# A change to a kernel

A Trainium2 kernel in raw Bass. Each change is traced through the code before it is run; then its result is given, and at the end why.

## The inputs

From the reference program:

~~~python
kernel_name = 'mk_macaron_d1_jaxref_r8_033e99'
~~~

The reference program's inputs, by name, type and shape:

~~~text
L0_attn_x: float32 [4, 1024, 128]
L0_attn_norm1_w: float32 [128]
L0_attn_in_proj_w: float32 [548, 128]
L0_attn_conv_w: float32 [288, 4]
L0_attn_conv_b: float32 [288]
L0_attn_A_log: float32 [4, 16]
L0_attn_dt_bias: float32 [4]
L0_attn_D: float32 [4]
L0_attn_out_proj_w: float32 [128, 256]
L0_attn_norm2_w: float32 [128]
L0_attn_gate_w: float32 [352, 128]
L0_attn_up_w: float32 [352, 128]
L0_attn_down_w: float32 [128, 352]
L0_ffn_sw1: float32 [128, 256]
L0_ffn_sw2: float32 [128, 256]
L0_ffn_sw3: float32 [256, 128]
L0_ffn_ew1: float32 [8, 128, 256]
L0_ffn_ew2: float32 [8, 128, 256]
L0_ffn_ew3: float32 [8, 256, 128]
L0_ffn_rw: float32 [128, 8]
L0_ffn_rb: float32 [8]
~~~

## The kernel

This version passes the check below. Parts that the changes do not touch are left out, as marked.

~~~python
import numpy as np
import concourse.bass as bass
from concourse import mybir
from contextlib import ExitStack
F32 = mybir.dt.float32
F32R = mybir.dt.float32r
U32 = mybir.dt.uint32
I16 = mybir.dt.int16
BF16 = mybir.dt.bfloat16
ALU = mybir.AluOpType
ACT = mybir.ActivationFunctionType
P = 128
TOK = 4096
BT = 512
NB = TOK // BT
TT = BT // P
HID = 256
NE = 8
WIDE = 2 * P
NT = 2 * TOK // WIDE + NE - 1
STRIDE = TOK + WIDE
DUMMY = NE * STRIDE
ROW = P + 2
# ... lines 24 to 33 stand in the diff
SEQ = TOK // NSEQ
SQ = SEQ // BT
DI = 256
NH = 4
DH = DI // NH
DS = 16
TAPS = 4
CH = 32
CT = P // CH
CB = BT // CH
FF = 352
FC = 3
RMS_EPS = 1e-6
IN_COLS = 2 * DI + 2 * DS + NH
ROUND = 1.5 * 2 ** 23
TWO_PI = 6.283185
LARGEST = 5e34
C_NORM1, C_NORM2, C_CONVB, C_CONVBC, C_ALOG, C_DTB, C_D, C_OFFC, C_OFFB, C_TAPBC = 0, 1, 2, 4, 5, 6, 7, 9, 10, 11
NCOL = 15
ARENA = 9219
class Steps:
    def __init__(self, eng, sem, per, turn):
        self.eng, self.sem, self.per, self.turn, self.k = eng, sem, per, turn, 0
    def step(self, instruction):
        self.k += 1
        instruction.then_inc(self.sem, 1)
    def settle(self):
        self.eng.wait_ge(self.sem, self.turn * self.per + self.k)
    def close(self):
        assert self.k == self.per, (self.k, self.per)
class Own:
    def __init__(self, eng, sem):
        self.eng, self.sem, self.k = eng, sem, 0
    def step(self, instruction):
        self.k += 1
        instruction.then_inc(self.sem, 1)
    def settle(self):
        self.eng.wait_ge(self.sem, self.k)
def macaron(nc, A, out):
    ctx = ExitStack()
    with ctx:
# ... lines 75 to 177 left out
        w_down = sb("w_down", [P, FC, P])
# ... lines 179 to 231 left out
        hf = part(1, [P, FC, BT])
# ... lines 233 to 270 left out
        logits_read = sem("logits_read")
# ... lines 272 to 277 left out
        rank_read = sem("rank_read")
# ... lines 279 to 310 left out
        (amv_ready, arstd_ready, zn_ready, zt_ps_ready, zt_ready, bc_ps_ready, dt_ps_ready, silu_bc_done,
         bct_ps_ready, bc_n2_ready, bc_norm_ready, bcn_ready, rep_ps_ready, softplus_parts, dt_ready, theta_ready,
         inv_ready, decay_args_ready, decays_ready, angle_in_ready, turns_ready, phase_c_ready, phase_b_ready,
         sine_c_done, sine_b_done, cf_ready, cfs_ready, bf_ready, cfx_ready, tm_ps_ready, tm_ready, gram_ps_ready,
         gram_ready, ds_ps_ready, state_ready, o_ps_ready, y_ready, mix_ps_ready, hmv_ready, hr_ready, hn_ready,
         hnt_ps_ready, hnt_ready, gate_ps_ready, up_ps_ready, silu_g_done, hf_ready, ffn_ps_ready, mixer_done,
# ... lines 317 to 324 left out
        u_ps_ready, z_ps_ready, silu_u_done, silu_z_done = ([sem(f"m_{n}{k}") for k in range(2)] for n in ("u_ps", "z_ps", "silu_u", "silu_z"))
        (bc_raw_ready, bc_conv_ready, bc_rep_ready, logs_ready, h_added, rep_c_read, rep_b_read, mix_read) = (
            sem("m_" + n) for n in ("bc_raw", "bc_conv", "bc_rep", "logs", "h_added", "rep_c_read", "rep_b_read", "mix_read"))
        def xt_slot(turn):
            return xt_at[turn % 4 if turn < NB + AHEAD else turn % 2]
# ... lines 330 to 332 left out
        def after(eng, semaphore, value):
            if not (isinstance(value, int) and value <= 0):
                eng.wait_ge(semaphore, value)
        def do(work, block, *which):
            if block:
                work(*block, *which)
        def early(block):
            return block if block and SQ * block[0] + block[1] < EARLY else None
# ... lines 341 to 355 left out
        def _(sp):
# ... lines 357 to 388 left out
            for call in range(2):
# ... lines 390 to 397 left out
                sp.wait_ge(b_ps_ready, 2 * (NB, NB + AHEAD)[call])
# ... lines 399 to 446 left out
        def pool_mixer(pool, ffn_own):
# ... lines 448 to 516 left out
                pool.wait_ge(decays_ready, 3 * n + 3)
                pool.tensor_tensor(cfs[:, q, :].rearrange("p (t j c) -> p t j c", t=TT, j=CT),
                                   t6[q].rearrange("p (t j c) -> p t j c", t=TT, j=CT),
                                   to_chunk.broadcast_to([P, TT, CT, CH]), ALU.mult).then_inc(cfs_ready, 1)
            def gated_output(b, q, i):
                n = SQ * b + q
                at = slice(2 * i * P, 2 * (i + 1) * P)
                pool.wait_ge(oy_ready, 2 * n + i + 1)
                pool.wait_ge(silu_z_done[0], n + 1)
                pool.wait_ge(silu_z_done[1], n + 1)
                pool.tensor_tensor(zs[:, q, :, at], zs[:, q, :, at], us[:, q, :, at], ALU.mult).then_inc(y_ready, 1)
            def tail(b, q):
                pool.wait_ge(hmv_ready, SQ * b + q + 1)
                pool.tensor_tensor(hsm[:, 2, :], hsm[:, 1, :], minus_half[:, 0, :], ALU.pow).then_inc(hr_ready, 1)
            def h_norm(b, q):
                n = SQ * b + q
                pool.wait_ge(hr_ready, n + 1)
                after(pool, hnt_ps_ready, n)
                for t in range(TT):
                    r = pool.tensor_scalar(hn[:, t, :], hb[:, t, :], hsm[:, 2, t:t + 1], None, ALU.mult)
                r.then_inc(hn_ready, 1)
            def h_add(b, q):
                n = SQ * b + q
                pool.wait_ge(hmv_ready, n + 1)
                at = slice(n * TT, (n + 1) * TT)
                pool.tensor_tensor(x[:, at, :], x[:, at, :], hb, ALU.add).then_inc(h_added, 1)
            def dt_sum(b, q):
                n = SQ * b + q
                pool.wait_ge(softplus_parts, n + 1)
                pool.tensor_tensor(t1[q], t0[q], t1[q], ALU.add).then_inc(dt_ready, 1)
            def angle_in(b, q):
                pool.wait_ge(inv_ready, SQ * b + q + 1)
                pool.tensor_tensor(t2[q], t2[q], t4[q], ALU.mult).then_inc(angle_in_ready, 1)
            def route_rstd(b, q):
                n = SQ * b + q
                if n == 0:
                    pool_rows_again(pool)
                pool_rstd(pool, ffn_own, NB + n)
            def route_scatter(b, q, k):
                pool_scatter(pool, NB + SQ * b + q, (2 * k, 2 * k + 1))
            def body(at):
# ... lines 558 to 566 stand in the diff
                do(c_relative, at(-4))
# ... lines 568 to 577 stand in the diff
            pool.iota(iota[:, :], pattern=[[0, TT], [1, NE]], base=0, channel_multiplier=0,
                      allow_small_or_imprecise_dtypes=True).then_inc(route_const, 1)
            pool.iota(rows[:, :, P + 1].rearrange("p (n t) -> p n t", t=TT), pattern=[[2 * BT, NB], [2, TT]], base=0, channel_multiplier=2 * TT,
                      allow_small_or_imprecise_dtypes=True).then_inc(route_const, 1)
            pool.iota(region[:, :], pattern=[[STRIDE, NE]], base=0, channel_multiplier=0,
                      allow_small_or_imprecise_dtypes=True).then_inc(route_const, 1)
            pool.iota(base[:, 0, :], pattern=[[STRIDE, NE]], base=0, channel_multiplier=0,
                      allow_small_or_imprecise_dtypes=True).then_inc(route_const, 1)
            pool.iota(tile_iota[:, :], pattern=[[1, NT]], base=0, channel_multiplier=0,
                      allow_small_or_imprecise_dtypes=True).then_inc(route_const, 1)
            pool.iota(tile_row[:, :], pattern=[[WIDE, NT]], base=0, channel_multiplier=0,
                      allow_small_or_imprecise_dtypes=True).then_inc(route_const, 1)
            pool.memset(fill[:, :, 0:P], 0.0).then_inc(route_const, 1)
            pool.memset(fill[:, :, P:P + 1], -1.0).then_inc(route_const, 1)
            pool.memset(fill[:, :, P + 1:P + 2], float(4 * TOK)).then_inc(route_const, 1)
            pool.memset(ones[:, :], 1.0).then_inc(rank_const, 1)
            pool.memset(earlier[:, :], 1.0).then_inc(rank_const, 1)
            pool.wait_ge(rank_const, 2)
            pool.affine_select(out=earlier[:, :], in_=earlier[:, :], compare_op=ALU.is_gt, fill=0.0, base=0,
                               pattern=[[1, P]], channel_multiplier=-1).then_inc(rank_const, 1)
        def pool_rstd(pool, own, turn, blocks=1):
            at = slice(turn % NB, turn % NB + blocks)
            pool.wait_ge(mv_ready, turn + blocks)
            own.step(pool.tensor_scalar(var_eps[:, at, :], mv[:, at, :, 1], LN_EPS, None, ALU.add))
            own.settle()
            pool.tensor_tensor(rstd[:, at, :], var_eps[:, at, :], minus_half[:, 0:blocks, :], ALU.pow).then_inc(rstd_ready, blocks)
        def pool_scatter(pool, turn, which=range(2 * TT)):
            n = turn % NB
            pool.wait_ge(pos_ready, turn + 1)
            for i in which:
                if NB <= turn < NB + PACED and i % 2 == 0:
                    pool.wait_ge(scattered, 16 * (turn * 2 * TT + i))
                pool.indirect_dma_start(xs, bass.IndirectOffsetOnAxis(pos[:, n, i:i + 1], 0),
                                        rows[:, n * TT + i % TT, :], None).then_inc(scattered, 16)
        def pool_rows_again(pool):
            pool.wait_ge(combined, NB)
            pool.iota(rows[:, :, P + 1].rearrange("p (n t) -> p n t", t=TT), pattern=[[2 * BT, NB], [2, TT]], base=0, channel_multiplier=2 * TT,
                      allow_small_or_imprecise_dtypes=True).then_inc(tokens_again, 1)
        def pool_answers(pool, call, p):
            pair = call * NT + p
            pool.wait_ge(dest_ready, pair + 1)
# ... lines 619 to 624 left out
        def pool_ffn(pool, own, call):
# ... lines 626 to 637 left out
            else:
                for n in range(EARLY, NB):
# ... lines 640 to 659 left out
        def act_mixer(act):
# ... lines 661 to 702 left out
            def silu_z(b, q, k):
# ... lines 704 to 706 left out
                act.activation(zs[:, q, k, :], pb["z"][k], ACT.Silu).then_inc(silu_z_done[k], 1)
# ... lines 708 to 771 left out
            def tm_copy(b, q, k):
# ... lines 773 to 776 left out
                act.activation(tm[:, k % 2, :], pb["tm"][k][:, 0:DI + P], ACT.Copy).then_inc(tm_ready, 1)
            def hnt_copy(b, q):
                n = SQ * b + q
                act.wait_ge(hnt_ps_ready, n + 1)
                after(act, up_ps_ready, FC * n)
                act.activation(hnt, pb["hnt"], ACT.Copy, scale=col[:, C_NORM2:C_NORM2 + 1]).then_inc(hnt_ready, 1)
            def silu_gate(b, q, c):
                n = SQ * b + q
                rows = slice(0, min(P, FF - c * P))
                act.wait_ge(gate_ps_ready, FC * n + c + 1)
# ... lines 787 to 805 left out
            def body(at):
# ... lines 807 to 830 left out
                do(route_copy, early(at(-9)))
# ... lines 832 to 847 left out
        def act_xt(act, turn):
            act.wait_ge(xt_ps_ready, turn + 1)
            if turn >= NB + AHEAD:
# ... lines 851 to 878 left out
            if p >= 2:
                act.wait_ge(hid_e_done, turn - 1)
            act.activation(silu_a[:, p % 2, :], ps_pair[p % 2][:, 0, :], ACT.Silu).then_inc(silu_e_done, 1)
        def act_finish(act, n):
            act.wait_ge(block_in[n], 16 * 3)
            for t in range(TT):
                second = y_in[1][:, n, t, P:2 * P]
                r = act.activation(second, second, ACT.Copy, scale=share[:, 1, n * TT + t:n * TT + t + 1])
            r.then_inc(second_scaled, 1)
        def act_ffn(act):
            act_xt(act, 0)
            act_xt(act, 1)
            act.wait_ge(shared_in, 48)
            act.activation(w_shared_down[:, :, :], w_shared_down[:, :, :], ACT.Copy, scale=0.5).then_inc(shared_down_ready, 1)
            for n in range(NB + 1):
                if n:
                    act_silu(act, n - 1, 0)
                if n + 2 < NB:
                    act_xt(act, n + 2)
                if n:
                    act_silu(act, n - 1, 1)
                if n < NB:
                    act_w_hi(act, n)
            act_mixer_const(act)
            act_experts(act, 0)
        def act_ffn_again(act):
            act_xt(act, NB)
            act_xt(act, NB + 1)
            for n in range(AHEAD):
                act_silu(act, NB + n, 0)
                if EARLY + n < NB:
                    act_route_xt(act, EARLY + n, ps_t)
                act_silu(act, NB + n, 1)
                if n + 2 < AHEAD:
                    act_xt(act, NB + n + 2)
            act_experts(act, 1)
        def act_late(act):
            act_xt(act, NB + AHEAD)
            act_xt(act, NB + AHEAD + 1)
            for n in range(AHEAD, NB):
                act_silu(act, NB + n, 0)
# ... lines 920 to 928 stand in the diff
            which = which_table(mybir.EngineType.Activation, 0)
            act_choose(act, call, 0, which)
            act_choose(act, call, 1, which)
            act_tanh(act, call)
            act_split(act, call, 0)
            act_split(act, call, 1)
            for p in range(-1, NT):
                if p + 1 < NT:
                    act_silu_e(act, call, p + 1)
                if p + 3 < NT:
                    act_split(act, call, p + 3)
                if 2 <= p + 3 < NT:
                    if (p + 3) % GROUP == 0:
                        which += which_table(mybir.EngineType.Activation, p + 3)
                    act_choose(act, call, p + 3, which)
        @block.scalar
        def _(act):
            act_ffn(act)
            act.wait_ge(mixer_const, MIXER_CONST)
            act_mixer(act)
            act_ffn_again(act)
            act_late(act)
        def dve_mixer_const(dve):
            dve.wait_ge(conv_in, 32)
            for k in range(TAPS):
                r = dve.tensor_tensor(w_tap[:, k, :], taps_in[:, k, 0:DI], columns_in[:, DI:2 * DI], ALU.mult)
            r.then_inc(mixer_const_dve, 1)
        def dve_mixer(dve, combine, ffn_own):
            own = Own(dve, own_dve_front)
            def step(instruction):
                own.step(instruction)
                own.settle()
            def chunks(t):
                return t.rearrange("p (c n) -> p c n", c=CB)
            def tile_chunks(t):
                return t.rearrange("p (t j c) -> p t j c", t=TT, j=CT)
            def flat(small):
                return small[:, :, :].rearrange("p t j -> p (t j)")
            def spread(small):
                return small.rearrange("p (c a) -> p c a", a=1).broadcast_to([P, CB, CH])
# ... lines 969 to 1107 left out
            def mixed(b, q):
# ... lines 1109 to 1111 left out
                dve.tensor_tensor(hb, hb, pb["mix"].rearrange("p (t d) -> p t d", t=TT), ALU.add).then_inc(mix_read, 1)
                dve.wait_ge(mix_read, n + 1)
# ... lines 1114 to 1117 left out
                for t in range(TT):
                    r = dve.bn_aggr(hmv[:, t, :], hstats[:, t, :])
                step(r)
                step(dve.tensor_tensor(hsm[:, 0, :], hmv[:, :, 0], hmv[:, :, 0], ALU.mult))
                dve.scalar_tensor_tensor(hsm[:, 1, :], hsm[:, 0, :], RMS_EPS, hmv[:, :, 1], ALU.add, ALU.add).then_inc(hmv_ready, 1)
            def ffn_hidden(b, q, c):
                n = SQ * b + q
                rows = slice(0, min(P, FF - c * P))
                dve.wait_ge(up_ps_ready, FC * n + c + 1)
                dve.wait_ge(silu_g_done, FC * n + c + 1)
                dve.tensor_tensor(hf[rows, c, :], hf[rows, c, :], pb["up"][c][rows], ALU.mult).then_inc(hf_ready, 1)
            def ffn_add(b, q):
                n = SQ * b + q
                dve.wait_ge(ffn_ps_ready, n + 1)
                dve.wait_ge(h_added, n + 1)
                dve.tensor_tensor(x_block(b, q), x_block(b, q), pb["down"].rearrange("p (t d) -> p t d", t=TT),
                                  ALU.add).then_inc(mixer_done, 1)
            def route_stats(b, q):
                n = SQ * b + q
                dve.wait_ge(mixer_done, n + 1)
                dve_stats(dve, ffn_own, NB + n)
            def route_rows(b, q):
                dve_norm(dve, NB + SQ * b + q)
            def route_choice(b, q):
                dve_route(dve, ffn_own, NB + SQ * b + q, pb["rl"])
            def route_places(b, q):
                dve_places(dve, ffn_own, NB + SQ * b + q, pb["rk"])
            def body(at):
                do(b_between, at(-4))
                do(route_stats, at(-7))
                do(ffn_hidden, at(-6), 0)
                do(ffn_hidden, at(-6), 1)
                do(mixed, at(-5))
                do(ffn_hidden, at(-6), 2)
                do(state_update, at(-5), 3)
                do(stats_of, at(3))
                do(route_rows, not_last(at(-7)))
                do(gram_copy, at(-4), 0)
                do(bc_squares, at(-3))
                do(gram_copy, at(-4), 1)
                do(combined_block, at(4))
# ... lines 1159 to 1172 stand in the diff
                do(log_sums, at(-2))
                do(c_features, at(-3))
                do(b_features, at(-3))
                do(b_diagonal, at(-3))
            dve.wait_ge(mixer_const, MIXER_CONST)
            in_order(body)
        def dve_w_lo(dve, e):
            dve.wait_ge(w_hi_ready, e + 1)
            dve.tensor_tensor(up_lo[:, e, :], w_raw[:, e, :], up_hi[:, e, :].bitcast(F32), ALU.subtract).then_inc(w_lo_ready, 1)
        def block_tiles(n):
            return slice(n * TT, (n + 1) * TT)
        def dve_stats(dve, own, turn):
            for t in range(TT):
                r = dve.bn_stats(stats[:, turn % NB, t, :], x[:, turn % NB * TT + t, :])
            own.step(r)
            own.settle()
            for t in range(TT):
                r = dve.bn_aggr(mv[:, turn % NB, t, :], stats[:, turn % NB, t, :])
            r.then_inc(mv_ready, 1)
        def dve_norm(dve, turn):
            dve.wait_ge(mv_ready, turn + 1)
            dve.wait_ge(rstd_ready, turn + 1)
            if turn == NB:
                dve.wait_ge(tokens_again, 1)
            for t in range(TT):
                at = turn % NB * TT + t
                r = dve.tensor_scalar(rows[:, at, 0:P], x[:, at, :], mv[:, turn % NB, t, 0:1], rstd[:, turn % NB, t:t + 1],
                                      ALU.subtract, ALU.mult)
            r.then_inc(rows_ready, 1)
        def dve_route(dve, own, turn, answers=ps_r):
            n = turn % NB
            dve.wait_ge(logits_ps_ready, turn + 1)
            dve.tensor_tensor(logits[:, :, :], answers[:, 0:TT * NE].rearrange("p (t e) -> p t e", t=TT),
                              rb[:, :].rearrange("p (a e) -> p a e", a=1).broadcast_to([P, TT, NE]),
                              ALU.add).then_inc(logits_read, 1)
            dve.wait_ge(logits_read, turn + 1)
            for t in range(TT):
                r = dve.max(top[:, t, :], logits[:, t, :])
            own.step(r)
            own.settle()
            for t in range(TT):
# ... lines 1214 to 1228 left out
        def dve_places(dve, own, turn, answers=ps_k):
# ... lines 1230 to 1234 left out
            dve.tensor_tensor(base[:, n + 1, :], base[:, n, :], answers[:, TT * NE:TT * NE + NE], ALU.add).then_inc(rank_read, 1)
# ... lines 1236 to 1242 left out
        def dve_tiles(dve, own, call):
            dve.wait_ge(rank_read, NB * (call + 1))
# ... lines 1245 to 1330 left out
        def dve_ffn(dve, own):
            def arrived(n):
                dve.wait_ge(block_in[n], 16)
            arrived(0)
            dve_stats(dve, own, 0)
            dve_norm(dve, 0)
            arrived(1)
            dve_stats(dve, own, 1)
            dve.wait_ge(small_in, 32)
            dve.wait_ge(route_const, ROUTE_CONST)
            dve_route(dve, own, 0)
            dve_norm(dve, 1)
            dve_places(dve, own, 0)
            for m in (2, 3):
                arrived(m)
                dve_stats(dve, own, m)
            dve_route(dve, own, 1)
            arrived(4)
            dve_stats(dve, own, 4)
            dve_places(dve, own, 1)
            for m in range(5, NB):
                arrived(m)
                dve_stats(dve, own, m)
            dve_norm(dve, 2)
            dve_w_lo(dve, 0)
            for n in range(1, NB + 2):
                if n + 2 < NB:
                    dve_norm(dve, n + 2)
                if n + 1 < NB:
                    dve_route(dve, own, n + 1)
                if n <= NB:
                    dve_hid(dve, n - 1, 0)
                if n + 1 < NB:
                    dve_places(dve, own, n + 1)
                if n + 2 == NB:
                    dve_tiles(dve, own, 0)
                if n <= NB:
                    dve_hid(dve, n - 1, 1)
                if n >= 2:
                    dve_shared(dve, n - 2)
                if n < NB:
                    dve_w_lo(dve, n)
            dve_mixer_const(dve)
# ... lines 1374 to 1379 stand in the diff
                if 1 <= n <= NB - EARLY:
# ... lines 1381 to 1388 stand in the diff
                    dve_route(dve, own, NB + EARLY + n)
                if n == NB - EARLY:
                    dve_tiles(dve, own, 1)
            dve_experts(dve, own, 1)
        def dve_late(dve, n):
            for k in range(2):
                if n < NB:
                    dve_hid(dve, NB + n, k)
            if n > AHEAD:
                dve_shared(dve, NB + n - 1)
        def dve_experts(dve, own, call):
            dve.wait_ge(which_ready, call + 1)
            which = which_table(mybir.EngineType.DVE, 0)
            dve.wait_ge(w_lo_ready, NE)
            dve_choose(dve, call, 0, which)
            dve_choose(dve, call, 1, which)
            dve_gates(dve, own, call)
            dve_split(dve, call, 0)
            dve_split(dve, call, 1)
            for p in range(-1, NT):
                if p + 1 < NT:
                    dve_hid_e(dve, call, p + 1)
                if p >= 0:
                    dve_answer(dve, call, p)
                if p + 3 < NT:
                    dve_split(dve, call, p + 3)
                if 2 <= p + 3 < NT:
                    if (p + 3) % GROUP == 0:
                        which += which_table(mybir.EngineType.DVE, p + 3)
                    dve_choose(dve, call, p + 3, which)
            own.settle()
        @block.vector
        def _(dve):
            own = Own(dve, own_dve)
# ... lines 1423 to 1432 stand in the diff
            pe.wait_ge(mixer_const_dve, 1)
            pe.wait_ge(mixer_const_act, 2)
            pe.wait_ge(wm_in, 96)
        def pe_mixer(pe):
            def transposes(target, source):
                for t in range(TT):
                    r = pe.transpose(target[:, t * P:(t + 1) * P], source(t), ident[:, :])
                return r
            def projected(target, weights, taps):
                for k in range(taps):
                    shift = k if taps > 1 else TAPS - 1
                    r = pe.matmul(target, weights(k), zt[:, shift:shift + BT], start=(k == 0), stop=(k == taps - 1))
                return r
            def z_features(b, q):
                n = SQ * b + q
                pe.wait_ge(zn_ready, n + 1)
                after(pe, zt_ready, 2 * (n - 1) + 2)
                after(pe, gram_ready, TT * (n - 2) + 1)
                transposes(pb["zt"], lambda t: zn[:, t, :]).then_inc(zt_ps_ready, 1)
            def project_dt(b, q):
                n = SQ * b + q
                pe.wait_ge(zt_ready, 2 * n + 2)
                after(pe, silu_u_done[1], n)
                after(pe, state_ready, TT * (n - 2) + 1)
                projected(pb["dt"], lambda tap: w_dt, 1).then_inc(dt_ps_ready, 1)
            def project_u(b, q, k):
                n = SQ * b + q
                pe.wait_ge(zt_ready, 2 * n + 2)
                if k == 0:
                    after(pe, silu_u_done[0], n)
                    after(pe, state_ready, TT * (n - 2) + 2)
                    after(pe, hnt_ready, n - 2)
                if k == 1:
                    after(pe, dt_read, n + 1)
                    after(pe, rep_c_read, n)
                projected(pb["u"][k], lambda tap: w_tap[:, tap, k * P:(k + 1) * P], TAPS).then_inc(u_ps_ready[k], 1)
            def project_z(b, q, k):
                n = SQ * b + q
                pe.wait_ge(zt_ready, 2 * n + 2)
                if k == 0:
                    after(pe, silu_z_done[0], n)
                    after(pe, tm_ready, TT * (n - 2) + 4)
                    after(pe, hf_ready, FC * (n - 3) + 2)
                if k == 1:
                    after(pe, silu_z_done[1], n)
                    after(pe, mix_read, n - 1)
                projected(pb["z"][k], lambda tap: w_z[:, k * P:(k + 1) * P], 1).then_inc(z_ps_ready[k], 1)
            def project_bc(b, q):
                n = SQ * b + q
                pe.wait_ge(zt_ready, 2 * n + 2)
                after(pe, bc_n2_ready, n)
                after(pe, rx_ready, min(n - 4, EARLY))
                for t in range(TT):
                    r = pe.matmul(pb["bc"][t * 2 * DS:(t + 1) * 2 * DS, 0:TAPS - 1 + P], w_bc[:, :],
                                  zt[:, t * P:t * P + TAPS - 1 + P], start=True, stop=True)
                r.then_inc(bc_ps_ready, 1)
            def bc_tokens(b, q):
                n = SQ * b + q
                pe.wait_ge(silu_bc_done, n + 1)
                after(pe, bc_raw_ready, n + 1)
                after(pe, rep_b_read, n)
                after(pe, hf_ready, FC * (n - 3) + 3)
                pe.transpose(pb["bct"][:, 0:P], bc_silu[:, :], ident[:, :]).then_inc(bct_ps_ready, 1)
            def bc_features(b, q):
                n = SQ * b + q
                pe.wait_ge(bc_rep_ready, n + 1)
                after(pe, dt_read, min(n + 2, NB))
                after(pe, bc_raw_ready, min(n + 2, NB))
                after(pe, mixer_done, n - 2)
                after(pe, rx_ready, min(n - 3, EARLY))
                transposes(pb["rep_b"], lambda t: bc_rep[:, 2 * t].rearrange("p r n -> p (r n)"))
                transposes(pb["rep_c"], lambda t: bc_rep[:, 2 * t + 1].rearrange("p r n -> p (r n)")).then_inc(rep_ps_ready, 1)
            def token_major(b, q, k):
                n = SQ * b + q
                if k == 0:
                    pe.wait_ge(bf_ready, n + 1)
                    pe.wait_ge(silu_u_done[0], n + 1)
                    pe.wait_ge(silu_u_done[1], n + 1)
                if k == 2:
                    after(pe, silu_z_done[1], min(n + 2, NB))
# ... lines 1513 to 1519 stand in the diff
                if k == 1:
                    after(pe, state_ready, TT * (n - 1) + 3)
                    after(pe, hf_ready, FC * (n - 2) + 1)
                for p in range(2):
                    pe.transpose(pb["tm"][k][:, p * P:(p + 1) * P], us[:, q, p, k * P:(k + 1) * P], ident[:, :])
                pe.transpose(pb["tm"][k][:, DI:DI + P], bf[:, k, (CT - 1) * P:CT * P], ident[:, :]).then_inc(tm_ps_ready, 1)
            def make_gram(b, q, k):
                n = SQ * b + q
                if k == 0:
                    pe.wait_ge(bf_ready, n + 1)
                    pe.wait_ge(cfx_ready, NH * n + NH)
                if k == 1:
                    after(pe, silu_u_done[0], min(n + 2, NB))
                    after(pe, hnt_ready, n - 1)
                if k == 2:
                    after(pe, tm_ready, TT * n + 2)
                if k == 3:
                    after(pe, state_ready, TT * (n - 1) + 4)
                if k == 0:
                    after(pe, zt_ready, min(2 * (n + 1) + 2, 2 * NB))
                    after(pe, oy_ready, 2 * (n - 1) + 2)
                    after(pe, silu_g_done, FC * (n - 2) + 3)
                for j in range(CT):
                    r = pe.matmul(pb["gram"][k][:, j * P:(j + 1) * P], bf[:, k, j * P:(j + 1) * P],
                                  cfx[:, k, j * P:(j + 1) * P], start=True, stop=True)
                r.then_inc(gram_ps_ready, 1)
            def state_sum(b, q, k):
                n = SQ * b + q
                pe.wait_ge(tm_ready, TT * n + k + 1)
                if k == 0:
                    after(pe, tm_ready, TT * n + 1)
                if k == 1:
                    after(pe, gram_ready, TT * n + 2)
                if k == 2:
                    after(pe, gram_ready, TT * n + 3)
                if k == 3:
                    after(pe, gram_ready, TT * n + 4)
                    after(pe, silu_g_done, FC * (n - 1) + 1)
                pe.matmul(pb["ds"][k][:, 0:DI], tm[:, k % 2, DI:], tm[:, k % 2, 0:DI], start=True,
                          stop=True).then_inc(ds_ps_ready, 1)
            def outputs(b, q, k):
                n = SQ * b + q
                tile = TT * n + k
                pe.wait_ge(tm_ready, tile + 1)
                pe.wait_ge(gram_ready, tile + 1)
                if k == 0:
                    pe.wait_ge(cfs_ready, n + 1)
                if k or q:
                    pe.wait_ge(state_ready, tile)
                else:
                    pe.wait_ge(state_clear, b + 1)
                if k % 2 == 0:
                    after(pe, oy_ready, 2 * n + k // 2)
                if k == 0:
                    after(pe, zt_ready, min(2 * (n + 2) + 2, 2 * NB))
                    after(pe, gram_ready, TT * n + 1)
                for p in range(2):
                    at = slice(p * 2 * P + (k % 2) * P, p * 2 * P + (k % 2 + 1) * P)
                    pe.matmul(pb["o"][:, at], state[:, k % 2, p * P:(p + 1) * P], cfs[:, q, k * P:(k + 1) * P],
                              start=True, stop=False)
                    for i in range(2):
                        h = 2 * p + i
                        r = pe.matmul(pb["o"][i * DH:(i + 1) * DH, at], tm[:, k % 2, h * DH:(h + 1) * DH],
                                      gram[:, k % 2, :, h, :], start=False, stop=True)
                r.then_inc(o_ps_ready, 1)
            def out_project(b, q):
# ... lines 1586 to 1592 stand in the diff
                        r = pe.matmul(pb["mix"][:, at], zs[:, q, k, at], w_out[:, k, :], start=(k == 0), stop=(k == 1))
                r.then_inc(mix_ps_ready, 1)
            def h_features(b, q):
                n = SQ * b + q
                pe.wait_ge(hn_ready, n + 1)
                after(pe, state_ready, min(TT * (n + 1) + 2, TT * NB))
                after(pe, hnt_ready, n)
                transposes(pb["hnt"], lambda t: hn[:, t, :]).then_inc(hnt_ps_ready, 1)
            def gate_up(b, q, c):
                n = SQ * b + q
                m = min(P, FF - c * P)
                pe.wait_ge(hnt_ready, n + 1)
                if c == 0:
                    after(pe, gram_ready, min(TT * (n + 1) + 4, TT * NB))
                    after(pe, state_ready, min(TT * (n + 1) + 3, TT * NB))
                    after(pe, state_ready, TT * n + 4)
                    after(pe, hf_ready, FC * (n - 1) + 1)
                if c == 1:
# ... lines 1611 to 1617 stand in the diff
                    after(pe, rx_ready, min(n - 1, EARLY))
                    after(pe, hf_ready, FC * (n - 1) + 3)
                pe.matmul(pb["gate"][c][0:m], w_gate[:, c * P:c * P + m], hnt, start=True, stop=True).then_inc(gate_ps_ready, 1)
                pe.matmul(pb["up"][c][0:m], w_up[:, c * P:c * P + m], hnt, start=True, stop=True).then_inc(up_ps_ready, 1)
            def down(b, q):
                n = SQ * b + q
                pe.wait_ge(hf_ready, FC * n + FC)
                after(pe, dt_read, min(n + 5, NB))
                after(pe, state_ready, min(TT * (n + 2) + 1, TT * NB))
                after(pe, mixer_done, n)
                for t in range(TT):
                    at = slice(t * P, (t + 1) * P)
                    for c in range(FC):
                        m = min(P, FF - c * P)
                        r = pe.matmul(pb["down"][:, at], hf[0:m, c, at], w_down[0:m, c, :], start=(c == 0), stop=(c == FC - 1))
                r.then_inc(ffn_ps_ready, 1)
            def route_xt(b, q):
                n = SQ * b + q
                after(pe, bc_n2_ready, min(n + 5, NB))
                after(pe, hf_ready, min(FC * (n + 1) + 3, FC * NB))
# ... lines 1638 to 1655 stand in the diff
                do(make_gram, at(-5), 3)
# ... lines 1657 to 1662 stand in the diff
                do(project_bc, at(-3))
# ... lines 1664 to 1670 stand in the diff
                do(gate_up, at(-6), 0)
                do(gate_up, at(-6), 1)
                do(project_u, at(-3), 0)
                do(out_project, at(-5))
                do(project_u, at(-3), 1)
                do(gate_up, at(-6), 2)
                do(project_z, at(-3), 0)
                do(state_sum, at(-5), 3)
                do(make_gram, at(-4), 0)
                do(token_major, at(-4), 0)
                do(project_z, at(-3), 1)
                do(token_major, at(-4), 1)
                do(bc_tokens, at(-3))
            in_order(body)
        def pe_xt(pe, turn):
            pe.wait_ge(rows_ready, turn + 1)
            after(pe, xt_ready, turn)
            for t in range(TT):
                r = pe.transpose(ps_t[:, t * P:(t + 1) * P], rows[:, turn % NB * TT + t, 0:P], ident[:, :])
            r.then_inc(xt_ps_ready, 1)
        def pe_route_xt(pe, n, answers):
            pe.wait_ge(rows_ready, NB + n + 1)
            for t in range(TT):
                r = pe.transpose(answers[:, t * P:(t + 1) * P], rows[:, n * TT + t, 0:P], ident[:, :])
            r.then_inc(rx_ps_ready, 1)
        def pe_route_logits(pe, n, answers):
            pe.wait_ge(rx_ready, n + 1)
            for t in range(TT):
                r = pe.matmul(answers[:, t * NE:(t + 1) * NE], xr[:, t * P:(t + 1) * P], rw[:, :], start=True, stop=True)
            r.then_inc(logits_ps_ready, 1)
        def pe_logits(pe, turn):
            pe.wait_ge(xt_ready, turn + 1)
            after(pe, logits_read, turn)
            for t in range(TT):
                r = pe.matmul(ps_r[:, t * NE:(t + 1) * NE], xt_at[turn % 4][:, t * P:(t + 1) * P], rw[:, :], start=True, stop=True)
            r.then_inc(logits_ps_ready, 1)
        def pe_rank(pe, turn, answers=ps_k):
            pe.wait_ge(chosen_ready, turn + 1)
            m = chosen[:, turn % 2, :]
            pe.matmul(answers[:, 0:TT * NE], earlier[:, :], m, start=True, stop=False)
            for t in range(1, TT):
# ... lines 1712 to 1768 left out
        def pe_ffn(pe):
# ... lines 1770 to 1775 left out
            for n in range(NB + 1):
# ... lines 1777 to 1783 left out
                if n + 1 < NB:
                    pe.wait_ge(rank_read, n + 1)
# ... lines 1786 to 1794 left out
        def pe_ffn_again(pe):
            pe.wait_ge(mixer_done, NB)
            pe.wait_ge(rank_read, NB + EARLY)
            pe_xt(pe, NB)
            pe_xt(pe, NB + 1)
            for n in range(AHEAD + 1):
                late = EARLY + n
                if n < AHEAD:
# ... lines 1803 to 1806 left out
                if 0 <= n - 1 < NB - EARLY:
                    pe.wait_ge(rank_read, NB + late - 1)
                    pe_rank(pe, NB + late - 1)
                if n < AHEAD:
                    pe_up(pe, NB + n, 1)
                if late < NB:
                    pe.wait_ge(logits_read, NB + late)
                    pe_route_logits(pe, late, ps_r)
                if n + 2 < AHEAD:
# ... lines 1816 to 1821 left out
        def pe_late(pe):
            pe.wait_ge(answer_ready, 2 * NT)
            pe_xt(pe, NB + AHEAD)
            pe_xt(pe, NB + AHEAD + 1)
            for n in range(AHEAD, NB + 1):
# ... lines 1827 to 1831 left out
                if n > AHEAD:
                    pe_down(pe, NB + n - 1)
        def pe_experts(pe, call):
            pe.wait_ge(which_ready, call + 1)
            which = which_table(mybir.EngineType.PE, 0)
            pe.wait_ge(shared_added, (NB, NB + AHEAD)[call])
# ... lines 1838 to 1896 left out
~~~

## The check

Each version is built for the chip and then run in the instruction-level simulator with its race detector on. The run must end, and the outputs must be finite and agree with the reference within bounds. A version can fail by a data race, a semaphore race, a deadlock, NaN or inf, wrong values, a read of memory that it has not written, or a refusal by the build. The simulator fills memory that was never written with NaN and refuses most reads of bytes that still belong to an earlier tile.

## Change 1, to the kernel above

~~~diff
--- before.py
+++ after.py
@@ -24,10 +24,10 @@
 XIN = 4
 YRING = 4
 GROUP = 16
-EARLY = 5
+EARLY = 7
 PACED = 3
 BACK = (4, NB)
-LATE = 2
+LATE = 4
 AHEAD = NB - LATE
 LN_EPS = 1e-5
 NSEQ = 4
@@ -558,9 +558,9 @@
                 do(bc_conv, at(-3))
                 do(gated_output, at(-5), 1)
                 do(norms, at(-1))
-                do(route_scatter, early(at(-9)), 0)
+                do(route_scatter, early(at(-8)), 0)
                 do(route_rstd, at(-7))
-                do(route_scatter, early(at(-9)), 1)
+                do(route_scatter, early(at(-8)), 1)
                 do(angle_in, at(-3))
                 do(log_refs, at(-3))
                 do(bc_norms, at(-3))
@@ -568,10 +568,10 @@
                 do(tail, at(-5))
                 do(h_norm, at(-5))
                 do(h_add, at(-5))
-                do(route_scatter, early(at(-9)), 2)
+                do(route_scatter, early(at(-8)), 2)
                 do(dt_sum, at(-2))
                 do(bc_spread, at(-3))
-                do(route_scatter, early(at(-9)), 3)
+                do(route_scatter, early(at(-8)), 3)
                 do(gated_output, at(-4), 0)
             in_order(body)
         def pool_route_const(pool):
@@ -920,9 +920,7 @@
                 act_silu(act, NB + n, 1)
                 if n + 2 < NB:
                     act_xt(act, NB + n + 2)
-                if n > AHEAD:
-                    act_finish(act, n - AHEAD - 1)
-            for n in range(LATE - 1, NB):
+            for n in range(NB):
                 act_finish(act, n)
         def act_experts(act, call):
             act.wait_ge(which_ready, call + 1)
@@ -1159,14 +1157,14 @@
                 do(state_update, at(-4), 0)
                 do(phase_sums, at(-3))
                 do(sine_args_c, at(-3))
-                do(route_choice, early(at(-8)))
+                do(route_choice, early(at(-7)))
                 do(gram_copy, at(-4), 2)
                 do(state_update, at(-4), 1)
                 do(bc_normed, at(-3))
                 do(outputs, at(-4), 0)
                 do(gram_copy, at(-4), 3)
                 do(state_update, at(-4), 2)
-                do(route_places, early(at(-8)))
+                do(route_places, early(at(-7)))
                 do(ffn_add, at(-6))
                 do(sine_args_b, at(-3))
                 do(outputs, at(-4), 1)
@@ -1374,6 +1372,7 @@
             dve_experts(dve, own, 0)
         def dve_ffn_again(dve, own):
             dve.wait_ge(mixer_done, NB)
+            dve_norm(dve, NB + NB - 1)
             for n in range(AHEAD + 1):
                 if n < AHEAD:
                     dve_hid(dve, NB + n, 0)
@@ -1381,8 +1380,6 @@
                     dve_places(dve, own, NB + EARLY + n - 1)
                 if n < AHEAD:
                     dve_hid(dve, NB + n, 1)
-                if n == 0:
-                    dve_norm(dve, NB + NB - 1)
                 if n:
                     dve_shared(dve, NB + n - 1)
                 if n < NB - EARLY:
@@ -1423,10 +1420,9 @@
             dve_ffn(dve, own)
             dve_mixer(dve, lambda n: dve_combine(dve, own, 0, n), own)
             dve_ffn_again(dve, own)
-            dve_late(dve, AHEAD)
+            for n in range(AHEAD, NB + 1):
+                dve_late(dve, n)
             for n in range(NB):
-                if AHEAD + n < NB:
-                    dve_late(dve, AHEAD + n + 1)
                 dve_finish(dve, own, n)
         def pe_mixer_const(pe):
             pe.wait_ge(mixer_const, MIXER_CONST)
@@ -1513,7 +1509,7 @@
                     after(pe, mix_read, n)
                 if k == 3:
                     after(pe, silu_z_done[0], min(n + 2, NB))
-                    after(pe, logits_read, NB + min(n - 3, EARLY))
+                    after(pe, logits_read, NB + min(n - 2, EARLY))
                 if k == 0:
                     after(pe, silu_u_done[1], min(n + 2, NB))
                     after(pe, rep_c_read, n + 1)
@@ -1586,7 +1582,7 @@
                 n = SQ * b + q
                 pe.wait_ge(y_ready, 2 * n + 2)
                 after(pe, tm_ready, TT * n + 3)
-                after(pe, rank_read, NB + min(n - 3, EARLY))
+                after(pe, rank_read, NB + min(n - 2, EARLY))
                 for t in range(TT):
                     at = slice(t * P, (t + 1) * P)
                     for k in range(2):
@@ -1611,7 +1607,7 @@
                     after(pe, oy_ready, min(2 * (n + 1) + 2, 2 * NB))
                     after(pe, tm_ready, min(TT * (n + 1) + 4, TT * NB))
                     after(pe, silu_g_done, FC * (n - 1) + 3)
-                    after(pe, logits_read, NB + min(n - 2, EARLY))
+                    after(pe, logits_read, NB + min(n - 1, EARLY))
                 if c == 2:
                     after(pe, silu_g_done, FC * n + 2)
                     after(pe, rep_b_read, min(n + 3, NB))
@@ -1638,18 +1634,17 @@
                 pe_route_xt(pe, n, pb["rx"])
             def route_logits(b, q):
                 n = SQ * b + q
-                after(pe, silu_z_done[0], min(n + 6, NB))
-                after(pe, hf_ready, min(FC * (n + 2) + 2, FC * NB))
+                after(pe, silu_z_done[0], min(n + 5, NB))
+                after(pe, hf_ready, min(FC * (n + 1) + 2, FC * NB))
                 pe_route_logits(pe, n, pb["rl"])
             def route_rank(b, q):
                 n = SQ * b + q
-                after(pe, tm_ready, min(TT * (n + 4) + 3, TT * NB))
-                after(pe, mix_read, min(n + 4, NB))
+                after(pe, tm_ready, min(TT * (n + 3) + 3, TT * NB))
+                after(pe, mix_read, min(n + 3, NB))
                 pe_rank(pe, NB + n, pb["rk"])
             def body(at):
                 do(make_gram, at(-5), 1)
                 do(state_sum, at(-5), 0)
-                do(route_logits, early(at(-9)))
                 do(z_features, at(-3))
                 do(token_major, at(-5), 2)
                 do(make_gram, at(-5), 2)
@@ -1657,6 +1652,7 @@
                 do(route_xt, early(at(-8)))
                 do(project_dt, at(-3))
                 do(outputs, at(-5), 0)
+                do(route_logits, early(at(-8)))
                 do(state_sum, at(-5), 1)
                 do(outputs, at(-5), 1)
                 do(down, at(-7))
@@ -1664,7 +1660,7 @@
                 do(state_sum, at(-5), 2)
                 do(token_major, at(-5), 3)
                 do(h_features, at(-6))
-                do(route_rank, early(at(-9)))
+                do(route_rank, early(at(-8)))
                 do(outputs, at(-5), 2)
                 do(outputs, at(-5), 3)
                 do(bc_features, at(-4))
~~~

### Trace

1. The diff, in order.
 - Constants: `EARLY` 5 to 7, `LATE` 2 to 4, so `AHEAD` goes from 6 to 4 (NB = 8).
 - Pool: four `route_scatter` calls go from at(-9) to at(-8) (`pos`, `rows`, `scattered`).
 - ACT late: the `act_finish` calls leave the loop and run afterwards for all 8 blocks (`y_in`, `share`, `second_scaled`).
 - DVE body: `route_choice` and `route_places` go from at(-8) to at(-7).
 - DVE again: `dve_norm(dve, NB + NB - 1)` goes to the front.
 - DVE main: all `dve_late` calls now precede all `dve_finish` calls.
 - PE guards: `logits_read` in `token_major` k=3 becomes n-2; `rank_read` in `out_project` n-2; `logits_read` in `gate_up` c=1 n-1.
 - PE `route_logits` and `route_rank`: their waits name blocks one earlier. Both go to at(-8), with logits placed after `outputs(-5),0`.

2. PE order in tick T. `route_xt(T-8)` comes first, then `project_dt`, `outputs(T-5,0)`, `route_logits(T-8)`, and later `route_rank(T-8)`. Logits needs `pe.wait_ge(rx_ready, n + 1)`, which comes from ACT's `do(route_copy, early(at(-9)))`, unchanged and carrying a label one tick later. Does PE tick T now wait on an ACT operation that needs a later PE operation? `project_bc`, block T-3, already has `after(pe, rx_ready, min(n - 4, EARLY))`, that is, a count of T-7, which is the copy of block T-8. It stands in tick T. So ACT can already reach that copy from PE work issued before `project_bc`. Logits now waits slightly earlier; of the printed calls only `state_sum(1)`, `outputs(1)` and `down` stand between. `tm_copy` k=2 needs `token_major(2)`, which precedes logits. ACT lines 807 to 830 are left out, so a dependence there on those three cannot be excluded, though none shows.

3. Waits inside logits for n, with T = n+8. `silu_z_done[0] >= min(n+5, 8)` refers to block n+4, projected in PE tick n+7. `hf_ready >= 3(n+1)+2` is `ffn_hidden(n+1,1)`, near the top of DVE tick n+7. For n=0: values 5 and 5. For n=3: 8 and 14. For n=6: 8 and 23. All come before the wait.

4. Does DVE then answer without a cycle? DVE tick n+7 runs `state_update(n+3,0)` before `route_choice(n)`. That needs `state_sum(n+3,0)`, second in PE tick n+8 and ahead of logits. `gram_copy(n+3,1)` needs `make_gram(...,1)`, which is first. After the choice, `outputs(n+3,0)`, `gram_copy(3)` and `state_update(2)` precede `route_places(n)`. Their PE producers (`outputs` 0 and 1, `make_gram` 3, `state_sum` 2) all precede `route_rank(n)` or need nothing after it. The order is acyclic.

5. Banks reused after logits. The printed guards tie "rl" to the banks of `token_major` 3, `gate_up` 1 and `z[0]`. `token_major(n',3)` in tick n'+5 follows logits of n'-3 and waits `logits_read >= 8 + n'-2`, exactly that read: n'=3 gives 9, n'=7 gives 13. `gate_up(n,1)` in tick n+6 follows logits n-2 and waits 8+n-1. For n=7 that is 14, block 5; logits 6 comes in tick 14, after the last gate. The Trainium skill's PSUM page says a bank must be guarded by semaphore even for different addresses; these counts do so.

6. Rank. `tm_ready >= 4(n+3)+3` is the copy of `token_major(n+3,2)`, earlier in the same tick. `mix_read >= n+3` is block n+2, whose `out_project` was in tick n+7. `out_project(n')` in tick n'+5 waits `rank_read >= 8+n'-2`, block n'-3, ranked just above it. For n'=2 the value is 8, already reached by call 0; for n'=7 it is 13. Consistent.

7. Pool. In tick n+8 `route_scatter(n,0)` waits `pos_ready`, coming from DVE tick n+7. `route_rstd(n+1)` stands behind it. Could `route_places(n)` need that rstd? Only `route_rows(n+1)` does, in DVE tick n+8, or, for n = 6, `dve_norm(dve, NB + NB - 1)` after the mixer. `h_features(n+2)`, before rank, needs `hn_ready` from Pool tick n+7. No cycle.

8. End of the pipeline. The last scatter and rank, n=6, fall in tick 14, already needed by `route_stats(7)`. ACT's copy of block 6 falls in tick 15. The range of `in_order` is left out; a range ending at 15 would starve `rx_ready` for block 6. The use of at(-9) with a separate `early` filter suggests a range wide enough, but no printed line settles it.

9. After the mixer, NB - EARLY = 1. PE waits `rank_read >= 15`, reached by 8 + 7 places. At n=0 only block 7 is left: `act_route_xt(7)`, `pe_route_logits(7)` after `logits_read >= 15`, `dve_route(15)`. At n=1: `wait_ge(rank_read, 15)`, `pe_rank(15)`, `dve_places(15)`, `dve_tiles(1)`. Rows 15 are now written before the first `dve_hid`; its `rstd_ready >= 16` comes from Pool's tick 14, which waits for nothing in this phase. Every turn 8 to 15 is ranked once.

10. Late blocks are now 4 to 7. DVE: `dve_late(4)` gives hid 12; `dve_late(5..8)` gives hid 13 to 15 and shared 12 to 15. ACT runs silu 12 to 15 and xt 12 to 15. PE loops `range(AHEAD, NB + 1)`, down 12 to 15. Counts match.

11. `xt_slot` gives turns 12 to 15 slots 0, 1, 0, 1, so turn 14 now rewrites slot 0 soon after 12. ACT calls `act_xt(14)` after `act_silu(12, 1)`, which follows an up product of turn 12. The branch `if turn >= NB + AHEAD:` holds further lines, left out; that branch covers exactly these turns. The race is not shown by print.

12. Finish. `act_finish` waits `block_in[n] >= 48` and runs after all silu; DVE finishes after all late work. PE late work needs no finish, so putting finishes last cannot hold it back.

13. Forecast: the shifts are uniform across DVE, PE and Pool and every printed guard moves by one block with them. The riskiest access is the early logits wait against ACT's unchanged copy; where `project_bc` still runs, its `rx_ready` wait for the same copy stands only slightly later. The remaining doubts are the unseen loop range, which would hang, and the slot reuse. A pass is the likelier result.

Verdict before the run: it passes the check (chance of passing: 71 in 100).

### Result

The version passed the check. It also gave the right result on a Trainium2 chip.

## Why change 1 passed

A near version deadlocked:

~~~text
DeadlockException: Deadlock detected!
simulate(): machine quiescent with 13 timeline(s) still parked — deadlock:
  Core 0: ACT waits for PE, PE waits for DVE, DVE waits for ACT.
  Core 0: ACT is stuck at I-4331 (EventSemaphore, just before kernel.py:847): rx_ps_ready (Sem139) is 7 and must be >= 8. PE I-12784 (Matmult, kernel.py:1692) would add 1, but comes 3 instructions after I-12781, where PE is stuck.
  Core 0: PE is stuck at I-12781 (Matmult, kernel.py:1692): rows_ready (Sem134) is 15 and must be >= 16. DVE I-8056 (TensorScalarPtr, kernel.py:1197) would add 1, but comes 6 instructions after I-8049, where DVE is stuck.
[cut]
~~~

From that version to this one:

~~~diff
--- before.py
+++ after.py
@@ -1373,4 +1373,5 @@
         def dve_ffn_again(dve, own):
             dve.wait_ge(mixer_done, NB)
+            dve_norm(dve, NB + NB - 1)
             for n in range(AHEAD + 1):
                 if n < AHEAD:
@@ -1380,6 +1381,4 @@
                 if n < AHEAD:
                     dve_hid(dve, NB + n, 1)
-                if n == 0:
-                    dve_norm(dve, NB + NB - 1)
                 if n:
                     dve_shared(dve, NB + n - 1)
@@ -1422,8 +1421,7 @@
             dve_mixer(dve, lambda n: dve_combine(dve, own, 0, n), own)
             dve_ffn_again(dve, own)
-            dve_late(dve, AHEAD)
+            for n in range(AHEAD, NB + 1):
+                dve_late(dve, n)
             for n in range(NB):
-                if AHEAD + n < NB:
-                    dve_late(dve, AHEAD + n + 1)
                 dve_finish(dve, own, n)
         def pe_mixer_const(pe):
~~~

The easiest place to break was the hand-over after the mixer. With `EARLY = 7`, `act_route_xt(act, EARLY + n, ps_t)` at n = 0 asks for block 7, the last one, and ACT issues it between `act_silu(act, NB + n, 0)` and `act_silu(act, NB + n, 1)`. PE's transpose for it waits in `pe.wait_ge(rows_ready, NB + n + 1)`, which is 16.

The near version wrote those rows only after `dve_hid(dve, NB + n, 1)`. Its message closes the loop: ACT needs `rx_ps_ready` 8 and has 7; PE needs `rows_ready` 16 and has 15; the missing add belongs to DVE, stuck shortly before it and waiting for ACT. DVE's stuck wait is likely in that `dve_hid`, for the second silu, whose body is left out.

Here `dve_norm(dve, NB + NB - 1)` stands before the loop, so `rows_ready` reaches 16 first. With `EARLY = 5` the old place was safe: n = 0 asked for block 5 and block 7 came only at n = 2, after DVE had passed n = 0. The rule, no circular waits between in-order streams, comes from the code and the message.

The trace in hindsight. Step 9 came nearest: it noted that "Rows 15 are now written before the first `dve_hid`" and that block 7 is all that is left at n = 0. It did not set this against ACT's order between the two silus, so the loop that the moved line removes was not found. Step 13 ranked the early logits wait as riskiest; the near run blocked on the block 7 rows instead.

Steps 2, 8 and 11 left doors open on unprinted lines: ACT's body, the range of `in_order`, and the lines under `if turn >= NB + AHEAD:`. The pass settles the hang doubts of 2 and 8, and the slot reuse of 11 for the simulator's race detector.

To carry over. When a constant such as `EARLY` decides which block a later phase handles first, find who produces that block's data and check that the producer is issued before any wait in that phase for work that stands, directly or through another engine, behind the use of that data.
